# Per-unit weight loads on the sync queue, paced against the first batch chunk's embedding gathers

A Trainium2 kernel in raw Bass, reviewed for correctness before it was run.

## The reference

~~~python
import numpy as np
import jax
import jax.numpy as jnp
def _softmax(x, axis=-1):
    return jax.nn.softmax(x, axis=axis)
def _gelu(x):
    return jax.nn.gelu(x, approximate=True)
def _silu(x):
    return jax.nn.silu(x)
def _sigmoid(x):
    return jax.nn.sigmoid(x)
def _layernorm(x, axis=-1, eps=1e-05):
    m = jnp.mean(x, axis=axis, keepdims=True)
    v = jnp.var(x, axis=axis, keepdims=True)
    return (x - m) / jnp.sqrt(v + eps)
def _scatter_add(tgt, idx, src, axis=0):
    return tgt.at[idx].add(src)
def _segment_sum(src, seg, n):
    return jax.ops.segment_sum(src, seg, n)
kernel_name = 'mk_dlrm_tower_d1_rec_r8_cc7332'
def setup_inputs(seed: int=0):
    np.random.seed(seed)
    _w = jnp.asarray
    def _rec_inputs():
        import jax
        import jax.numpy as jnp
        _tk = jax.random.key(seed)
        dense_ctx = jax.random.normal(jax.random.fold_in(_tk, 190), (512, 16), jnp.float32)
        ids = jnp.stack([jax.random.randint(jax.random.fold_in(_tk, 200 + f), (512,), 0, v, jnp.int32) for f, v in enumerate([125000, 1000, 12500, 1000, 1250, 12500, 12500, 1000, 12500, 125000, 1250, 1250, 12500, 1250, 1000, 1000, 1250, 125000, 12500, 1000, 1000, 1250, 1250, 12500, 12500, 1250, 1000, 1000, 1000, 1000, 1250, 1000])], axis=1)
        tbl_0 = 0.05 * jax.random.normal(jax.random.fold_in(_tk, 500 + 0), (125000, 64), jnp.float32)
        tbl_1 = 0.05 * jax.random.normal(jax.random.fold_in(_tk, 500 + 1), (1000, 64), jnp.float32)
        tbl_2 = 0.05 * jax.random.normal(jax.random.fold_in(_tk, 500 + 2), (12500, 64), jnp.float32)
        tbl_3 = 0.05 * jax.random.normal(jax.random.fold_in(_tk, 500 + 3), (1000, 64), jnp.float32)
        tbl_4 = 0.05 * jax.random.normal(jax.random.fold_in(_tk, 500 + 4), (1250, 64), jnp.float32)
        tbl_5 = 0.05 * jax.random.normal(jax.random.fold_in(_tk, 500 + 5), (12500, 64), jnp.float32)
        tbl_6 = 0.05 * jax.random.normal(jax.random.fold_in(_tk, 500 + 6), (12500, 64), jnp.float32)
        tbl_7 = 0.05 * jax.random.normal(jax.random.fold_in(_tk, 500 + 7), (1000, 64), jnp.float32)
        tbl_8 = 0.05 * jax.random.normal(jax.random.fold_in(_tk, 500 + 8), (12500, 64), jnp.float32)
        tbl_9 = 0.05 * jax.random.normal(jax.random.fold_in(_tk, 500 + 9), (125000, 64), jnp.float32)
        tbl_10 = 0.05 * jax.random.normal(jax.random.fold_in(_tk, 500 + 10), (1250, 64), jnp.float32)
        tbl_11 = 0.05 * jax.random.normal(jax.random.fold_in(_tk, 500 + 11), (1250, 64), jnp.float32)
        tbl_12 = 0.05 * jax.random.normal(jax.random.fold_in(_tk, 500 + 12), (12500, 64), jnp.float32)
        tbl_13 = 0.05 * jax.random.normal(jax.random.fold_in(_tk, 500 + 13), (1250, 64), jnp.float32)
        tbl_14 = 0.05 * jax.random.normal(jax.random.fold_in(_tk, 500 + 14), (1000, 64), jnp.float32)
        tbl_15 = 0.05 * jax.random.normal(jax.random.fold_in(_tk, 500 + 15), (1000, 64), jnp.float32)
        tbl_16 = 0.05 * jax.random.normal(jax.random.fold_in(_tk, 500 + 16), (1250, 64), jnp.float32)
        tbl_17 = 0.05 * jax.random.normal(jax.random.fold_in(_tk, 500 + 17), (125000, 64), jnp.float32)
        tbl_18 = 0.05 * jax.random.normal(jax.random.fold_in(_tk, 500 + 18), (12500, 64), jnp.float32)
        tbl_19 = 0.05 * jax.random.normal(jax.random.fold_in(_tk, 500 + 19), (1000, 64), jnp.float32)
        tbl_20 = 0.05 * jax.random.normal(jax.random.fold_in(_tk, 500 + 20), (1000, 64), jnp.float32)
        tbl_21 = 0.05 * jax.random.normal(jax.random.fold_in(_tk, 500 + 21), (1250, 64), jnp.float32)
        tbl_22 = 0.05 * jax.random.normal(jax.random.fold_in(_tk, 500 + 22), (1250, 64), jnp.float32)
        tbl_23 = 0.05 * jax.random.normal(jax.random.fold_in(_tk, 500 + 23), (12500, 64), jnp.float32)
        tbl_24 = 0.05 * jax.random.normal(jax.random.fold_in(_tk, 500 + 24), (12500, 64), jnp.float32)
        tbl_25 = 0.05 * jax.random.normal(jax.random.fold_in(_tk, 500 + 25), (1250, 64), jnp.float32)
        tbl_26 = 0.05 * jax.random.normal(jax.random.fold_in(_tk, 500 + 26), (1000, 64), jnp.float32)
        tbl_27 = 0.05 * jax.random.normal(jax.random.fold_in(_tk, 500 + 27), (1000, 64), jnp.float32)
        tbl_28 = 0.05 * jax.random.normal(jax.random.fold_in(_tk, 500 + 28), (1000, 64), jnp.float32)
        tbl_29 = 0.05 * jax.random.normal(jax.random.fold_in(_tk, 500 + 29), (1000, 64), jnp.float32)
        tbl_30 = 0.05 * jax.random.normal(jax.random.fold_in(_tk, 500 + 30), (1250, 64), jnp.float32)
        tbl_31 = 0.05 * jax.random.normal(jax.random.fold_in(_tk, 500 + 31), (1000, 64), jnp.float32)
        _rk = jax.random.fold_in(_tk, 7)
        W_top1 = 0.0441942 * jax.random.normal(jax.random.fold_in(_tk, 801), (512, 512), jnp.float32)
        W_top2 = 0.0441942 * jax.random.normal(jax.random.fold_in(_tk, 802), (512, 256), jnp.float32)
        W_top3 = 0.0625 * jax.random.normal(jax.random.fold_in(_tk, 803), (256, 1), jnp.float32)
        b_top1 = jnp.zeros((512,), jnp.float32)
        b_top2 = jnp.zeros((256,), jnp.float32)
        return (dense_ctx, ids, tbl_0, tbl_1, tbl_2, tbl_3, tbl_4, tbl_5, tbl_6, tbl_7, tbl_8, tbl_9, tbl_10, tbl_11, tbl_12, tbl_13, tbl_14, tbl_15, tbl_16, tbl_17, tbl_18, tbl_19, tbl_20, tbl_21, tbl_22, tbl_23, tbl_24, tbl_25, tbl_26, tbl_27, tbl_28, tbl_29, tbl_30, tbl_31, W_top1, b_top1, W_top2, b_top2, W_top3)
    dense_ctx, ids, tbl_0, tbl_1, tbl_2, tbl_3, tbl_4, tbl_5, tbl_6, tbl_7, tbl_8, tbl_9, tbl_10, tbl_11, tbl_12, tbl_13, tbl_14, tbl_15, tbl_16, tbl_17, tbl_18, tbl_19, tbl_20, tbl_21, tbl_22, tbl_23, tbl_24, tbl_25, tbl_26, tbl_27, tbl_28, tbl_29, tbl_30, tbl_31, W_top1, b_top1, W_top2, b_top2, W_top3 = _rec_inputs()
    def _L0_rec_setup():
        import jax, jax.numpy as jnp
        import numpy as np
        FIELDS = 32
        EMBED = 64
        BATCH = 1024
        PAIR = FIELDS * (FIELDS - 1) // 2
        def _pair_ids(fields):
            pairs = np.array([(i, j) for i in range(fields - 1) for j in range(i + 1, fields)], dtype=np.int32)
            return (jnp.asarray(pairs[:, 0]), jnp.asarray(pairs[:, 1]))
        key = jax.random.key(seed)
        k1, k2 = jax.random.split(key)
        inputs = jax.random.normal(k1, (BATCH, FIELDS, EMBED), dtype=jnp.float32)
        w = 0.05 * jax.random.normal(k2, (PAIR, EMBED, EMBED), dtype=jnp.float32)
        return {'inputs': inputs, 'w': w}
    _L0_rec_all = _L0_rec_setup()
    _L0_rec_in = {k: v for k, v in _L0_rec_all.items() if k in ('w',)}
    del _L0_rec_all
    return {'dense_ctx': dense_ctx, 'ids': ids, 'tbl_0': tbl_0, 'tbl_1': tbl_1, 'tbl_2': tbl_2, 'tbl_3': tbl_3, 'tbl_4': tbl_4, 'tbl_5': tbl_5, 'tbl_6': tbl_6, 'tbl_7': tbl_7, 'tbl_8': tbl_8, 'tbl_9': tbl_9, 'tbl_10': tbl_10, 'tbl_11': tbl_11, 'tbl_12': tbl_12, 'tbl_13': tbl_13, 'tbl_14': tbl_14, 'tbl_15': tbl_15, 'tbl_16': tbl_16, 'tbl_17': tbl_17, 'tbl_18': tbl_18, 'tbl_19': tbl_19, 'tbl_20': tbl_20, 'tbl_21': tbl_21, 'tbl_22': tbl_22, 'tbl_23': tbl_23, 'tbl_24': tbl_24, 'tbl_25': tbl_25, 'tbl_26': tbl_26, 'tbl_27': tbl_27, 'tbl_28': tbl_28, 'tbl_29': tbl_29, 'tbl_30': tbl_30, 'tbl_31': tbl_31, 'W_top1': W_top1, 'b_top1': b_top1, 'W_top2': W_top2, 'b_top2': b_top2, 'W_top3': W_top3, 'L0_rec_w': _L0_rec_in['w']}
def reference(dense_ctx, ids, tbl_0, tbl_1, tbl_2, tbl_3, tbl_4, tbl_5, tbl_6, tbl_7, tbl_8, tbl_9, tbl_10, tbl_11, tbl_12, tbl_13, tbl_14, tbl_15, tbl_16, tbl_17, tbl_18, tbl_19, tbl_20, tbl_21, tbl_22, tbl_23, tbl_24, tbl_25, tbl_26, tbl_27, tbl_28, tbl_29, tbl_30, tbl_31, W_top1, b_top1, W_top2, b_top2, W_top3, L0_rec_w):
    import jax
    import jax.numpy as jnp
    def _L0_rec_ref(inputs, w):
        import jax, jax.numpy as jnp
        import numpy as np
        FIELDS = 32
        EMBED = 64
        BATCH = 1024
        PAIR = FIELDS * (FIELDS - 1) // 2
        def _pair_ids(fields):
            pairs = np.array([(i, j) for i in range(fields - 1) for j in range(i + 1, fields)], dtype=np.int32)
            return (jnp.asarray(pairs[:, 0]), jnp.asarray(pairs[:, 1]))
        ids_x, ids_y = _pair_ids(FIELDS)
        p = inputs[:, ids_x, :]
        q = inputs[:, ids_y, :]
        pw = jnp.einsum('bpi,pij->bpj', p, w)
        out = jnp.einsum('bpj,bpj->bp', pw, q)
        return out
    e = jnp.stack([tbl_0[ids[:, 0]], tbl_1[ids[:, 1]], tbl_2[ids[:, 2]], tbl_3[ids[:, 3]], tbl_4[ids[:, 4]], tbl_5[ids[:, 5]], tbl_6[ids[:, 6]], tbl_7[ids[:, 7]], tbl_8[ids[:, 8]], tbl_9[ids[:, 9]], tbl_10[ids[:, 10]], tbl_11[ids[:, 11]], tbl_12[ids[:, 12]], tbl_13[ids[:, 13]], tbl_14[ids[:, 14]], tbl_15[ids[:, 15]], tbl_16[ids[:, 16]], tbl_17[ids[:, 17]], tbl_18[ids[:, 18]], tbl_19[ids[:, 19]], tbl_20[ids[:, 20]], tbl_21[ids[:, 21]], tbl_22[ids[:, 22]], tbl_23[ids[:, 23]], tbl_24[ids[:, 24]], tbl_25[ids[:, 25]], tbl_26[ids[:, 26]], tbl_27[ids[:, 27]], tbl_28[ids[:, 28]], tbl_29[ids[:, 29]], tbl_30[ids[:, 30]], tbl_31[ids[:, 31]]], axis=1)
    z = _L0_rec_ref(e, L0_rec_w)
    z = z.reshape(z.shape[0], -1)
    h = jnp.concatenate([z, dense_ctx], axis=1)
    h = jnp.maximum(h @ W_top1 + b_top1, 0.0)
    h = jnp.maximum(h @ W_top2 + b_top2, 0.0)
    y = h @ W_top3
    return y
_drawn_inputs = setup_inputs
def setup_inputs(seed=0):
    import zlib
    import numpy as np
    out = dict(_drawn_inputs(seed))
    spreads = {'b_top1': (0.0, 0.1), 'b_top2': (0.0, 0.1)}
    factors = {'tbl_0': 6.385,
     'tbl_1': 6.276,
     'tbl_2': 6.088,
     'tbl_3': 6.251,
     'tbl_4': 4.962,
     'tbl_5': 6.122,
     'tbl_6': 5.944,
     'tbl_7': 5.289,
     'tbl_8': 5.962,
     'tbl_9': 5.735,
     'tbl_10': 6.242,
     'tbl_11': 5.129,
     'tbl_12': 5.207,
     'tbl_13': 5.271,
     'tbl_14': 5.662,
     'tbl_15': 5.547,
     'tbl_16': 5.424,
     'tbl_17': 6.175,
     'tbl_18': 5.146,
     'tbl_19': 5.368,
     'tbl_20': 5.792,
     'tbl_21': 5.583,
     'tbl_22': 5.76,
     'tbl_23': 6.19,
     'tbl_24': 6.027,
     'tbl_25': 5.515,
     'tbl_26': 5.587,
     'tbl_27': 6.062,
     'tbl_28': 5.813,
     'tbl_29': 5.884,
     'tbl_30': 5.893,
     'tbl_31': 5.97}
    for name, (base, spread) in spreads.items():
        noise = np.random.default_rng([zlib.crc32(name.encode()), seed]).standard_normal(out[name].shape)
        drawn = base * np.exp(spread * noise) if base else spread * noise
        out[name] = jnp.asarray(drawn.astype(out[name].dtype))
    for name, factor in factors.items():
        out[name] = (out[name] * factor).astype(out[name].dtype)
    return out
~~~

## The kernel before

This version passed the check below.

~~~python
from contextlib import ExitStack
import numpy as np
import concourse.bass as bass
from concourse import mybir
F32 = mybir.dt.float32
I32 = mybir.dt.int32
U32 = mybir.dt.uint32
ALU = mybir.AluOpType
ACT = mybir.ActivationFunctionType
AXIS = mybir.AxisListType
P = 128
FIELDS = 32
EMB = 64
BATCH = 512
BCH = BATCH // P
DENSE = 16
H1, H2 = 512, 256
N1, N2 = H1 // P, H2 // P
KP = FIELDS // 2
UNITS = []
for _j in range(KP // 4):
    for _k in range(4 * _j, 4 * _j + 4):
        UNITS += [("four", _k, 4 * _m) for _m in range(_j)]
        if _k % 4 >= 2:
            UNITS.append(("a" if _k % 4 == 2 else "b", _k, 4 * _j))
NU = len(UNITS)
NS = BCH * NU
TURNED = [2, 3, 4, 6, 9, 10, 11, 12, 15, 16, 19, 20, 21, 23, 24, 28]
SUMMED = [u for u in range(NU) if u not in TURNED]
NT, NA = len(TURNED), len(SUMMED)
ZCH = 4
ZA = 2
ZU = NA // ZA
Z_ORDER = [z for z in range(ZCH) if z != ZA - 1] + [ZA - 1]
assert NU == 32 and NT == 16 and all(UNITS[u][0] == "four" for u in TURNED)
assert ZCH * P == FIELDS * (FIELDS - 1) // 2 + DENSE
BY_VECTOR = [{0: 3, 4: 10, 5: 10, 7: 14, 10: 19, 12: 25, 13: 29}, {2: 6, 4: 9, 6: 12, 7: 17, 10: 19, 12: 22}, {1: 6, 4: 9, 5: 11, 8: 16, 10: 20, 12: 23, 14: 27}, {0: 4}]
BY_POOL = (2, 3, 4, 6, 7, 8, 9, 10, 11, 12, 15)
def step_a(a):
    return a // NA * NU + SUMMED[a % NA]
def step_b(b):
    return b // NT * NU + TURNED[b % NT]
def row_summer(b):
    if b // NT == BCH - 1 and b % NT in BY_POOL:
        return "pool"
    return "dve" if b % NT in BY_VECTOR[b // NT] else "act"
def rows_done(b, engine):
    return sum(row_summer(v) == engine for v in range(b + 1))
def slot_of(u, bank, slot):
    kind, k, m = UNITS[u]
    if kind == "four":
        return k, m + slot, False
    if kind == "a":
        d = m + 1 - bank
        return [(k, m, False), (k, m + 1, False), (k - 1, m, False), (d, d, True)][slot]
    d = m + 2 + bank
    return (d, d, True) if slot == 3 else (k, m + slot, False)
def z_row(u, bank, slot, r):
    if u in TURNED:
        b = TURNED.index(u)
        return (ZA + b // 8) * P + b % 8 * 16 + 8 * bank + 2 * slot + r
    a = SUMMED.index(u)
    return a // ZU * P + 32 * (2 * bank + slot % 2) + 2 * (2 * (a % ZU) + slot // 2) + r
UR = 3
PR = 6
RB = 6
SB = 4
WCH = 16
WU = NU // WCH
W_EARLY = 3
ROWS_LATE = 4
MULTS = {"four": 1, "a": 3, "b": 2}
def mults(t):
    return sum(MULTS[UNITS[v % NU][0]] for v in range(t + 1))
def first(c, k):
    return c * NU + next(u for u in range(NU) if any(k in slot_of(u, b, s)[:2] for b in range(2) for s in range(4)))
XN = [1, 4, 4, 4]
GROUPS = [(0, k, 1) for k in range(KP)] + [(c, k, XN[c]) for c in range(1, BCH) for k in range(0, KP, XN[c])]
NG = len(GROUPS)
AHEAD = [4, 3, 9, 9]
MLP_AT = {'z': 4, 'l1a': 7, 'l1b': 12, 'l2': 17, 'l3': 24}
USERS = [(max(-1, first(c, k) - AHEAD[c]), "x", g) for g, (c, k, _) in enumerate(GROUPS)]
USERS += [((c + 1) * NU + at, what, c) for c in range(BCH) for what, at in MLP_AT.items()
          if c < BCH - 1 or what != "l1b"]
USERS.sort(key=lambda v: (min(v[0], NS), v[1] != "x", v[0], v[2]))
TURNS = {t: [v[1:] for v in USERS if v[0] == t] for t in range(-1, NS)}
PLACE = {v[1:]: i for i, v in enumerate(USERS)}
GROUP_OF = {(c, k + i): g for g, (c, k, n) in enumerate(GROUPS) for i in range(n)}
SUMS_LATE = 3
SUMS = {min(NS, step_a(SB * i + SB - 1) + SUMS_LATE): i for i in range(BCH * NA // SB)}
def dlrm_tower(nc, tables, ids, w, dense, w1, b1, w2, b2, w3, ident, out):
    with ExitStack() as ctx:
        def sb(name, shape, dt=F32):
            return ctx.enter_context(nc.sbuf_tensor(name, shape, dt))
        def ps(name, shape):
            return ctx.enter_context(nc.psum_tensor(name, shape, F32))
        def sem(name):
            return ctx.enter_context(nc.semaphore(name))
        idx = sb("idx", [P, BCH, FIELDS], I32)
        identity = sb("identity", [P, P])
        emb = sb("emb", [P, BCH, FIELDS, EMB])
        eT = sb("eT", [P, KP, BATCH])
        ws = sb("ws", [P, NU, 4, P])
        prod = sb("prod", [P, PR, 2, 4, P])
        turned = sb("turned", [P, RB, 2 * 4 * 2, EMB])
        zB = sb("zB", [P, 2, NT * 16])
        select = sb("select", [P, 64])
        zT = sb("zT", [P, ZCH, BATCH])
        w1s = sb("w1s", [P, ZCH, H1])
        w2s = sb("w2s", [P, N1, H2])
        w3s = sb("w3s", [P, N2])
        b1s = sb("b1s", [P, N1])
        b2s = sb("b2s", [P, N2])
        h1 = sb("h1", [P, N1, P])
        h2 = sb("h2", [P, N2, P])
        y = sb("y", [1, BATCH])
        pu = ps("pu", [P, UR, 2, 4, P])
        pt = ps("pt", [P, 4, P])
        pz = ps("pz", [P, ZA, P])
        s_idx = sem("idx_in")
        s_ident = sem("identity_in")
        s_emb = [sem(f"emb_in{i}") for i in range(BCH * KP)]
        s_w = [sem(f"w_in{i}") for i in range(WCH)]
        s_dense = sem("dense_in")
        s_mlp = sem("mlp_in")
        zeroed = sem("select_zeroed")
        selected = sem("select_ready")
        xt_ready = sem("transposed")
        zt_ready = sem("z_transposed")
        pt_read = sem("pt_read")
        rows_act = sem("rows_by_scalar")
        rows_dve = sem("rows_by_vector")
        halved = sem("halved_by_gpsimd")
        rows_pool = sem("rows_by_gpsimd")
        u_ready = sem("u_ready")
        mult_done = sem("mult_done")
        sum_done = sem("sum_done")
        z_out = sem("z_in_sbuf")
        h1_ready = sem("h1_ready")
        h1_dve = sem("h1_by_vector")
        h2_ready = sem("h2_ready")
        h2_dve = sem("h2_by_vector")
        y_ready = sem("y_ready")
        stored = sem("stored")
        block = ctx.enter_context(nc.Block())
        last = BCH - 1
        Z_EARLY = step_a(last * NA + NA - ZU - 1) + 3
        def cols(c):
            return slice(c * P, (c + 1) * P)
        def by_vector(c, n, of):
            return c == last and n >= of // 2
        def l1_out(c, n):
            if c < last or n == 0:
                return pt[:, n, :]
            return pu[:, (NS + 1) % UR, 0, 0, :] if n == 1 else pu[:, NS % UR, n - 2, 0, :]
        def l2_out(c, n):
            return pu[:, (NS + 1) % UR, 1, 0, :] if by_vector(c, n, N2) else pt[:, n, :]
        @block.sync
        def _(sp):
            sp.dma_start(idx[:], ids).then_inc(s_idx, 16)
            sp.dma_start(identity[:], ident).then_inc(s_ident, 16)
            for i in range(WCH):
                if i >= W_EARLY:
                    sp.wait_ge(s_emb[i - W_EARLY], 16 * 2)
                sp.dma_start(ws[:, WU * i:WU * (i + 1), :, :], w[:, WU * i:WU * (i + 1), :, :]).then_inc(s_w[i], 16)
            sp.dma_start(zT[:, 0:ZA, :], dense).then_inc(s_dense, 16)
            sp.dma_start(w1s[:], w1).then_inc(s_mlp, 16)
            sp.dma_start(w2s[:], w2).then_inc(s_mlp, 16)
            sp.dma_start(w3s[:], w3).then_inc(s_mlp, 16)
            sp.dma_start(b1s[:], b1).then_inc(s_mlp, 16)
            sp.dma_start(b2s[:], b2).then_inc(s_mlp, 16)
            sp.wait_ge(pt_read, len(USERS))
            sp.dma_start(out, y[:]).then_inc(stored, 16)
            sp.wait_ge(stored, 16)
        @block.gpsimd
        def _(pool):
            pool.wait_ge(s_idx, 16)
            for c in range(BCH):
                for x in range(FIELDS):
                    if c:
                        pool.wait_ge(u_ready, (c - 1) * NU + x + 1)
                    nc.gpsimd.indirect_dma_start(
                        out=emb[:, c, x, :], out_offset=None, in_=tables[x],
                        in_offset=bass.IndirectOffsetOnAxis(ap=idx[:, c, x:x + 1].bitcast(U32), axis=0),
                    ).then_inc(s_emb[c * KP + x // 2], 16)
            for b in range(last * NT, BCH * NT):
                if row_summer(b) == "pool":
                    pool.wait_ge(mult_done, mults(step_b(b)))
                    pool.wait_ge(zt_ready, last - 1)
                    halves = rows_done(b - 1, "pool") * 5
                    t = turned[:, b % RB, :, :]
                    for i in range(5):
                        n = EMB >> i + 1
                        if i:
                            pool.wait_ge(halved, halves + i)
                        nc.gpsimd.tensor_tensor(t[:, :, 0:n], t[:, :, 0:n], t[:, :, n:2 * n], ALU.add).then_inc(halved, 1)
                    pool.wait_ge(halved, halves + 5)
                    z = zB[:, last % 2, b % NT * 16:b % NT * 16 + 16]
                    nc.gpsimd.tensor_tensor(z, t[:, :, 0], t[:, :, 1], ALU.add).then_inc(rows_pool, 1)
        @block.scalar
        def _(act):
            def copy_x(g):
                c, k, n = GROUPS[g]
                act.wait_ge(xt_ready, g + 1)
                nc.scalar.copy(eT[:, k:k + n, cols(c)], pt[:, 0:n, :]).then_inc(pt_read, 1)
            def row_sums(b):
                act.wait_ge(mult_done, mults(step_b(b)))
                if b >= 2 * NT:
                    act.wait_ge(zt_ready, b // NT - 1)
                for v in range(16):
                    t = turned[:, b % RB, v, :]
                    i = nc.scalar.activation(t, t, ACT.Copy, accum_out=zB[:, b // NT % 2, b % NT * 16 + v:b % NT * 16 + v + 1])
                i.then_inc(rows_act, 1)
            def copy_z(c):
                act.wait_ge(zt_ready, c + 1)
                nc.scalar.copy(zT[:, ZA:ZCH, cols(c)], pt[:, 0:ZCH - ZA, :]).then_inc(pt_read, 1)
            def layer1(c, half):
                act.wait_ge(h1_ready, 2 * c + half + 1)
                act.wait_ge(s_mlp, 16 * 5)
                if c:
                    act.wait_ge(h2_ready, c)
                for n in range(2 * half, 2 * half + 2):
                    i = nc.scalar.activation(h1[:, n, :], l1_out(c, n), ACT.Relu, bias=b1s[:, n:n + 1])
                i.then_inc(pt_read, 1)
            def layer2(c):
                act.wait_ge(h2_ready, c + 1)
                if c:
                    act.wait_ge(y_ready, c)
                for n in range(N2):
                    if not by_vector(c, n, N2):
                        i = nc.scalar.activation(h2[:, n, :], l2_out(c, n), ACT.Relu, bias=b2s[:, n:n + 1])
                i.then_inc(pt_read, 1)
            def layer3(c):
                act.wait_ge(y_ready, c + 1)
                nc.scalar.copy(y[:, cols(c)], pt[0:1, 0, :]).then_inc(pt_read, 1)
            def through_pt(what, v):
                if what == "x":
                    copy_x(v)
                elif what == "z":
                    copy_z(v)
                elif what == "l1a":
                    layer1(v, 0)
                elif what == "l1b":
                    layer1(v, 1)
                elif what == "l2":
                    layer2(v)
                else:
                    layer3(v)
            for t in range(-1, NS + ROWS_LATE):
                for user in TURNS.get(t, ()):
                    through_pt(*user)
                for b in range(BCH * NT):
                    if step_b(b) == t - ROWS_LATE and row_summer(b) == "act":
                        row_sums(b)
            copy_z(last)
            layer1(last, 0)
            layer2(last)
            layer3(last)
        @block.vector
        def _(dve):
            nc.vector.memset(select[:], 0.0).then_inc(zeroed, 1)
            dve.wait_ge(zeroed, 1)
            nc.vector.memset(select[0:EMB, 30:31], 1.0).then_inc(selected, 1)
            nc.vector.memset(select[EMB:P, 31:32], 1.0).then_inc(selected, 1)
            def multiply(t):
                c, i = divmod(t, NU)
                kind, k, m = UNITS[i]
                u = pu[:, t % UR, :, :, :]
                dve.wait_ge(u_ready, t + 1)
                if i in TURNED:
                    b = c * NT + TURNED.index(i)
                    if b >= RB:
                        dve.wait_ge(rows_act, rows_done(b - RB, "act"))
                        dve.wait_ge(rows_dve, rows_done(b - RB, "dve"))
                        if rows_done(b - RB, "pool"):
                            dve.wait_ge(rows_pool, rows_done(b - RB, "pool"))
                    for f in range(m, m + 4):
                        dve.wait_ge(s_emb[c * KP + f], 16 * 2)
                    e = emb[:, c:c + 1, 2 * m:2 * m + 8, :].rearrange("p o f i -> p o (f i)").broadcast_to([P, 2, 4 * P])
                    nc.vector.tensor_tensor(turned[:, b % RB, :, :].rearrange("p (x f) i -> p x (f i)", x=2),
                                            u.rearrange("p x s i -> p x (s i)"), e, ALU.mult).then_inc(mult_done, 1)
                    return
                a = c * NA + SUMMED.index(i)
                p = prod[:, a % PR, :, :, :]
                dve.wait_ge(pt_read, PLACE["x", GROUP_OF[c, k]] + 1)
                if a >= PR:
                    dve.wait_ge(sum_done, a - PR + 1)
                def part(banks, slots, m0, m1):
                    e = eT[:, m0:m1, cols(c)].rearrange("p (o s) b -> p o s b", o=1)
                    e = e.broadcast_to([P, banks.stop - banks.start, slots.stop - slots.start, P])
                    nc.vector.tensor_tensor(p[:, banks, slots, :], u[:, banks, slots, :], e,
                                            ALU.mult).then_inc(mult_done, 1)
                if kind == "four":
                    part(slice(0, 2), slice(0, 4), m, m + 4)
                elif kind == "a":
                    part(slice(0, 2), slice(0, 2), m, m + 2)
                    part(slice(0, 1), slice(2, 4), m, m + 2)
                    part(slice(1, 2), slice(2, 4), m, m + 1)
                else:
                    part(slice(0, 2), slice(0, 3), m, m + 3)
                    nc.vector.tensor_tensor(p[:, :, 3, :], u[:, :, 3, :], eT[:, m + 2:m + 4, cols(c)],
                                            ALU.mult).then_inc(mult_done, 1)
            def row_sums(b):
                dve.wait_ge(mult_done, mults(step_b(b)))
                if b >= 2 * NT:
                    dve.wait_ge(zt_ready, b // NT - 1)
                nc.vector.tensor_reduce(zB[:, b // NT % 2, b % NT * 16:b % NT * 16 + 16], turned[:, b % RB, :, :],
                                        axis=AXIS.X, op=ALU.add).then_inc(rows_dve, 1)
            def z_rows(c, z0, z1):
                dve.wait_ge(s_dense, 16)
                dve.wait_ge(sum_done, c * NA + z1 * ZU)
                nc.vector.tensor_tensor(zT[:, z0:z1, cols(c)], pz[:, z0:z1, :], zT[:, z0:z1, cols(c)],
                                        ALU.add).then_inc(z_out, 1)
            for t in range(NS):
                multiply(t)
                for b in range(BCH * NT):
                    if row_summer(b) == "dve" and t == b // NT * NU + BY_VECTOR[b // NT][b % NT]:
                        row_sums(b)
                if t > NU and t % NU == 3:
                    z_rows(t // NU - 1, 0, ZA)
                if t == Z_EARLY:
                    z_rows(last, 0, ZA - 1)
            z_rows(last, ZA - 1, ZA)
            dve.wait_ge(h1_ready, 2 * BCH)
            for n in range(N1 // 2, N1):
                nc.vector.tensor_scalar(h1[:, n, :], l1_out(last, n), b1s[:, n:n + 1], 0.0, ALU.add,
                                        ALU.max).then_inc(h1_dve, 1)
            dve.wait_ge(h2_ready, BCH)
            for n in range(N2 // 2, N2):
                nc.vector.tensor_scalar(h2[:, n, :], l2_out(last, n), b2s[:, n:n + 1], 0.0, ALU.add,
                                        ALU.max).then_inc(h2_dve, 1)
        @block.tensor
        def _(pe):
            def pt_free(what, v):
                if PLACE[what, v]:
                    pe.wait_ge(pt_read, PLACE[what, v])
            def transpose_x(g):
                c, k, n = GROUPS[g]
                pt_free("x", g)
                for i in range(n):
                    pe.wait_ge(s_emb[c * KP + k + i], 16 * 2)
                    mm = nc.tensor.transpose(pt[:, i, :], emb[:, c, 2 * (k + i):2 * (k + i) + 2, :].rearrange("p f e -> p (f e)"),
                                             identity[:])
                mm.then_inc(xt_ready, 1)
            def transpose_z(c):
                pt_free("z", c)
                pe.wait_ge(rows_act, rows_done(c * NT + NT - 1, "act"))
                pe.wait_ge(rows_dve, rows_done(c * NT + NT - 1, "dve"))
                if c == last:
                    pe.wait_ge(rows_pool, rows_done(c * NT + NT - 1, "pool"))
                for i in range(ZCH - ZA):
                    mm = nc.tensor.transpose(pt[:, i, :], zB[:, c % 2, i * P:(i + 1) * P], identity[:])
                mm.then_inc(zt_ready, 1)
            def products(t):
                c, u = divmod(t, NU)
                if c == 0 and u % WU == 0:
                    pe.wait_ge(s_w[u // WU], 16)
                pe.wait_ge(pt_read, PLACE["x", GROUP_OF[c, UNITS[u][1]]] + 1)
                if t >= UR:
                    pe.wait_ge(mult_done, mults(t - UR))
                if u in TURNED:
                    for bank in range(2):
                        rows = slice(EMB * bank, EMB * (bank + 1))
                        i = nc.tensor.matmul(pu[:, t % UR, bank, :, :], eT[rows, UNITS[u][1], cols(c)], ws[rows, u, :, :],
                                             start=True, stop=True)
                    i.then_inc(u_ready, 1)
                    return
                for slot in range(4):
                    for bank in range(2):
                        k = slot_of(u, bank, slot)[0]
                        rows = slice(EMB * bank, EMB * (bank + 1))
                        i = nc.tensor.matmul(pu[:, t % UR, bank, slot, :], ws[rows, u, slot, :], eT[rows, k, cols(c)],
                                             start=True, stop=True)
                i.then_inc(u_ready, 1)
            def sums(a):
                c, i = divmod(a, NA)
                pe.wait_ge(mult_done, mults(step_a(a)))
                if i == 0 and c:
                    pe.wait_ge(z_out, c)
                if c == last and i == NA - ZU:
                    pe.wait_ge(z_out, BCH)
                for turn in range(2):
                    q = 2 * (i % ZU) + turn
                    for bank in range(2):
                        for v in range(2):
                            g = 2 * bank + v
                            mm = nc.tensor.matmul(pz[32 * g:32 * g + 32, i // ZU, :], select[:, 30 - 2 * q:62 - 2 * q],
                                                  prod[:, a % PR, bank, 2 * turn + v, :], start=(q == 0), stop=(q == 15))
                mm.then_inc(sum_done, 1)
            def layer1(c, ns, zs):
                for n in ns:
                    for z in zs:
                        i = nc.tensor.matmul(l1_out(c, n), w1s[:, z, n * P:(n + 1) * P], zT[:, z, cols(c)],
                                             start=(z == Z_ORDER[0]), stop=(z == Z_ORDER[-1]))
                    if z == Z_ORDER[-1] and n % 2:
                        i.then_inc(h1_ready, 1)
            def layer2(c):
                for n in range(N2):
                    for i in range(N1):
                        if by_vector(c, i, N1):
                            pe.wait_ge(h1_dve, i - 1)
                        else:
                            pe.wait_ge(pt_read, PLACE["l1a" if i < 2 else "l1b", c] + 1)
                        mm = nc.tensor.matmul(l2_out(c, n), w2s[:, i, n * P:(n + 1) * P], h1[:, i, :],
                                              start=(i == 0), stop=(i == N1 - 1))
                mm.then_inc(h2_ready, 1)
            def layer3(c):
                for i in range(N2):
                    if by_vector(c, i, N2):
                        pe.wait_ge(h2_dve, i)
                    else:
                        pe.wait_ge(pt_read, PLACE["l2", c] + 1)
                    mm = nc.tensor.matmul(pt[0:1, 0, :], w3s[:, i:i + 1], h2[:, i, :], start=(i == 0), stop=(i == N2 - 1))
                mm.then_inc(y_ready, 1)
            def through_pt(what, v):
                if what == "x":
                    transpose_x(v)
                elif what == "z":
                    transpose_z(v)
                elif what == "l1a":
                    pt_free("l1a", v)
                    pe.wait_ge(s_mlp, 16 * 5)
                    pe.wait_ge(z_out, v + 1)
                    layer1(v, (0, 1), Z_ORDER)
                elif what == "l1b":
                    pt_free("l1b", v)
                    layer1(v, (2, 3), Z_ORDER)
                elif what == "l2":
                    pt_free("l2", v)
                    layer2(v)
                else:
                    pt_free("l3", v)
                    layer3(v)
            def sums_of(i):
                for a in range(SB * i, SB * i + SB):
                    sums(a)
            pe.wait_ge(s_ident, 16)
            pe.wait_ge(selected, 2)
            for user in TURNS[-1]:
                through_pt(*user)
            for t in range(NS):
                products(t)
                for user in TURNS[t]:
                    through_pt(*user)
                if t in SUMS:
                    sums_of(SUMS[t])
            transpose_z(last)
            pe.wait_ge(z_out, BCH)
            pt_free("l1a", last)
            pe.wait_ge(mult_done, mults(NS - 2))
            layer1(last, range(N1), Z_ORDER[:-1])
            sums_of(BCH * NA // SB - 1)
            pe.wait_ge(z_out, BCH + 1)
            layer1(last, range(N1), Z_ORDER[-1:])
            through_pt("l2", last)
            through_pt("l3", last)
def kernel(**inputs):
    import concourse.bacc as bacc
    from concourse.bass_utils import run_bass_kernel_spmd
    w = np.asarray(inputs["L0_rec_w"])
    pair = {}
    for i in range(FIELDS - 1):
        for j in range(i + 1, FIELDS):
            pair[i, j] = len(pair)
    w_blocks = np.zeros((2, EMB, NU, 4, 2, EMB), np.float32)
    rows = np.zeros(ZCH * P, np.int64)
    dense_rows = []
    for u in range(NU):
        for slot in range(4):
            for bank in range(2):
                k, m, same = slot_of(u, bank, slot)
                for r in range(2):
                    row = z_row(u, bank, slot, r)
                    if same and r == bank:
                        rows[row] = len(pair) + len(dense_rows)
                        dense_rows.append(row)
                        continue
                    fields = (2 * k, 2 * k + 1) if same else (2 * m + r, 2 * k + bank)
                    block = w[pair[fields]]
                    w_blocks[bank, :, u, slot, r, :] = block if same and bank == 0 else block.T
                    rows[row] = pair[fields]
    w1 = np.asarray(inputs["W_top1"])[rows].reshape(ZCH, P, H1).transpose(1, 0, 2)
    dense = np.zeros((ZA * P, BATCH), np.float32)
    dense[dense_rows] = np.asarray(inputs["dense_ctx"]).T
    dense = dense.reshape(ZA, P, BATCH).transpose(1, 0, 2)
    arrays = {
        "ids": np.asarray(inputs["ids"]).reshape(BCH, P, FIELDS).transpose(1, 0, 2),
        "w": w_blocks.reshape(P, NU, 4, P),
        "dense": dense,
        "w1": w1,
        "b1": np.asarray(inputs["b_top1"]).reshape(N1, P).T,
        "w2": np.asarray(inputs["W_top2"]).reshape(N1, P, H2).transpose(1, 0, 2),
        "b2": np.asarray(inputs["b_top2"]).reshape(N2, P).T,
        "w3": np.asarray(inputs["W_top3"]).reshape(N2, P).T,
        "ident": np.eye(P, dtype=np.float32),
    }
    for f in range(FIELDS):
        arrays[f"tbl_{f}"] = np.asarray(inputs[f"tbl_{f}"])
    arrays = {f"in_{k}": np.ascontiguousarray(v) for k, v in arrays.items()}
    nc = bacc.Bacc("TRN2", target_bir_lowering=False, num_devices=1)
    aps = {k[3:]: nc.dram_tensor(k, v.shape, mybir.dt.from_np(v.dtype), kind="ExternalInput").ap()
           for k, v in arrays.items()}
    out = nc.dram_tensor("out_y", (BATCH, 1), F32, kind="ExternalOutput").ap()
    dlrm_tower(nc, [aps[f"tbl_{f}"] for f in range(FIELDS)], aps["ids"], aps["w"], aps["dense"],
               aps["w1"], aps["b1"], aps["w2"], aps["b2"], aps["w3"], aps["ident"],
               out.rearrange("b o -> o b"))
    r = run_bass_kernel_spmd(nc, [arrays], core_ids=[0])
    return r.results[0]["out_y"]
~~~

## The change

The pairwise weights `ws` are now loaded as 32 transfers, one per unit, each with its own semaphore, so that the first products can start once a single 256 KiB unit has landed. Four loads go out at once. Each later load is released when one more embedding gather of the first chunk has arrived, so weights and gathers share the DMA engines evenly. The dense features and the MLP weights are held back until the last gather of the first chunk is in.

~~~diff
--- before.py
+++ after.py
@@ -64,11 +64,10 @@
 UR = 3
 PR = 6
 RB = 6
 SB = 4
-WCH = 16
-WU = NU // WCH
-W_EARLY = 3
+W_AT_ONCE = 4
+W_LAG = 1
 ROWS_LATE = 4
 MULTS = {"four": 1, "a": 3, "b": 2}
 def mults(t):
     return sum(MULTS[UNITS[v % NU][0]] for v in range(t + 1))
@@ -119,9 +118,9 @@
         pz = ps("pz", [P, ZA, P])
         s_idx = sem("idx_in")
         s_ident = sem("identity_in")
         s_emb = [sem(f"emb_in{i}") for i in range(BCH * KP)]
-        s_w = [sem(f"w_in{i}") for i in range(WCH)]
+        s_w = [sem(f"w_in{i}") for i in range(NU)]
         s_dense = sem("dense_in")
         s_mlp = sem("mlp_in")
         zeroed = sem("select_zeroed")
         selected = sem("select_ready")
@@ -158,12 +157,14 @@
         @block.sync
         def _(sp):
             sp.dma_start(idx[:], ids).then_inc(s_idx, 16)
             sp.dma_start(identity[:], ident).then_inc(s_ident, 16)
-            for i in range(WCH):
-                if i >= W_EARLY:
-                    sp.wait_ge(s_emb[i - W_EARLY], 16 * 2)
-                sp.dma_start(ws[:, WU * i:WU * (i + 1), :, :], w[:, WU * i:WU * (i + 1), :, :]).then_inc(s_w[i], 16)
+            for u in range(NU):
+                if u >= W_AT_ONCE:
+                    g = u - W_AT_ONCE + W_LAG
+                    sp.wait_ge(s_emb[g // 2], 16 * (g % 2 + 1))
+                sp.dma_start(ws[:, u, :, :], w[:, u, :, :]).then_inc(s_w[u], 16)
+            sp.wait_ge(s_emb[KP - 1], 16 * 2)
             sp.dma_start(zT[:, 0:ZA, :], dense).then_inc(s_dense, 16)
             sp.dma_start(w1s[:], w1).then_inc(s_mlp, 16)
             sp.dma_start(w2s[:], w2).then_inc(s_mlp, 16)
             sp.dma_start(w3s[:], w3).then_inc(s_mlp, 16)
@@ -352,10 +353,10 @@
                     mm = nc.tensor.transpose(pt[:, i, :], zB[:, c % 2, i * P:(i + 1) * P], identity[:])
                 mm.then_inc(zt_ready, 1)
             def products(t):
                 c, u = divmod(t, NU)
-                if c == 0 and u % WU == 0:
-                    pe.wait_ge(s_w[u // WU], 16)
+                if c == 0:
+                    pe.wait_ge(s_w[u], 16)
                 pe.wait_ge(pt_read, PLACE["x", GROUP_OF[c, UNITS[u][1]]] + 1)
                 if t >= UR:
                     pe.wait_ge(mult_done, mults(t - UR))
                 if u in TURNED:
~~~

## The check

The check is the build for the chip, then a run in the instruction-level simulator with its race detector on. The run must end, and the outputs must be finite and agree with the reference within bounds. The ways it can end:

A. it passes
B. a data race: two accesses to the same memory (SBUF, PSUM or DRAM) that nothing orders, a PSUM bank conflict among them
C. a semaphore race: a wait that different increments can meet, or an increment or clear that is not ordered with a wait and can change what the wait sees
D. deadlock or hang: instructions wait on each other for ever, whether the build finds the cycle, the simulator stops, or the run times out
E. NaN or inf turns up in an output or on the way
F. wrong values: finite, but they differ from the reference by more than the check allows
G. a read of memory that was never written or still holds another tile's data, or an access out of bounds
H. the build refuses the kernel: no space, an operand or instruction that the hardware rules do not allow, or a check of the builder such as low-precision accumulation
I. the chip stops the program with an error

## The review, before the run

**Weight buffer `ws`.** The only writer is the sync queue, with one DMA per unit: `ws[:, u, :, :]` from `w[:, u, :, :]`. Both sides are `[128, 4, 128]` fp32, and the 32 slices are disjoint and cover the tensor. The reader is `products`, now behind `if c == 0: pe.wait_ge(s_w[u], 16)`. In chunk 0, `t = u` takes every value 0..31, so each semaphore gets one increment of 16 and one wait for 16. Chunks 1 to 3 read the same slices later in PE program order. No slice is rewritten. Safe.

**Deadlock.** The sync engine now waits on `s_emb[0]` to `s_emb[14]`, and on `s_emb[KP - 1]` before `dense`. All of these belong to chunk 0. Its gathers wait only on `s_idx`, because the `u_ready` wait sits under `if c:`. The index load is issued before any of the new waits. PE needs `s_w[u]`, which needs only chunk-0 gathers, so no cycle forms. The highest `g` is 31 - 4 + 1 = 28, giving index 14, which is in range.

**Dense and MLP loads.** They start later, but their readers still wait: `dve.wait_ge(s_dense, 16)`, and `s_mlp` at 80 for five DMAs. Nothing in chunk 0 that releases the sync engine depends on them. Safe.

**Semaphore budget.** There are 64 `s_emb`, 32 `s_w` and 23 others, 119 in all against 103 before. The chip has 256. Some may be reserved, which leaves a small build risk.

**Pacing waits on `s_emb`.** This is the place that deserves the least trust. The line is `sp.wait_ge(s_emb[g // 2], 16 * (g % 2 + 1))`. Each `s_emb[k]` is raised by two gathers, fields 2k and 2k+1, each with `.then_inc(s_emb[c * KP + x // 2], 16)`. Every wait in the old version asked for `16 * 2`, the full total, so completion order did not matter.

The new line asks for different values:
- u = 4: g = 1, `s_emb[0]` at 32. This is the full total.
- u = 5: g = 2, `s_emb[1]` at 16. This is half the total.
- u = 6: g = 3, `s_emb[1]` at 32.
- u = 31: g = 28, `s_emb[14]` at 16.

The odd values of u from 5 to 31 therefore make 14 waits at half the total.

Pool issues the gathers of fields 2 and 3 back to back in chunk 0, with no wait between them. Both are in flight together. The Trainium skill's page "DMA: Bandwidth & Descriptors" says that DMAs through one queue are not ordered at completion. It also says that a shared semaphore's intermediate value can be filled by a later DMA's early engine completions.

So 16 on `s_emb[1]` can come from field 2, from field 3, or from parts of both. No line orders one increment before the other ahead of this wait.

The numerical consequence is nil. The released DMA writes `ws` and reads nothing from `emb`, and PE and DVE still wait for 32 before reading `emb`. A wrong value or a data race is therefore not expected. The check, however, runs a race detector, and a wait that either of two unordered increments can meet is a semaphore race whether or not data depends on it. It would pass only if the detector treats gathers on the one Pool queue as completing in order. The old code, with a separate semaphore per pair and full-total waits throughout, gives no support for that.

**Other intermediate waits.** `mult_done`, `pt_read`, `sum_done`, `halved` and `h1_dve` are each raised by a single compute engine in program order, and the diff does not touch them.

**PSUM, layouts, numerics.** `pu`, `pt` and `pz`, the start/stop flags and the host-side weight packing are unchanged. SBUF shapes are also unchanged, so there is no new space demand and no new uninitialised read.

Chances: A 0.24, B 0.02, C 0.67, D 0.01, E 0.005, F 0.01, G 0.005, H 0.035, I 0.005.

Forecast: C

## The result

The version failed with a semaphore race.

~~~text
SemaphoreRace: SP (I-61) waits for semaphore $103 emb_in1 >= 16, which can be met by Pool (I-135) (incremented it to 16) and also by Pool (I-138) (incremented it to 32): on hardware the wait may pass after either.
~~~

## The repair

A later version passed the same check. Against the failing version:

~~~diff
--- before.py
+++ after.py
@@ -160,8 +160,7 @@
             sp.dma_start(identity[:], ident).then_inc(s_ident, 16)
             for u in range(NU):
                 if u >= W_AT_ONCE:
-                    g = u - W_AT_ONCE + W_LAG
-                    sp.wait_ge(s_emb[g // 2], 16 * (g % 2 + 1))
+                    sp.wait_ge(s_emb[(u - W_AT_ONCE) // 2 + W_LAG], 16 * 2)
                 sp.dma_start(ws[:, u, :, :], w[:, u, :, :]).then_inc(s_w[u], 16)
             sp.wait_ge(s_emb[KP - 1], 16 * 2)
             sp.dma_start(zT[:, 0:ZA, :], dense).then_inc(s_dense, 16)
~~~

## Why

The fault is the pacing wait in the sync block: `sp.wait_ge(s_emb[g // 2], 16 * (g % 2 + 1))`, with `g = u - W_AT_ONCE + W_LAG`.

Each chunk-0 semaphore `s_emb[k]` receives two increments of 16, from the gathers of fields 2k and 2k+1, through `.then_inc(s_emb[c * KP + x // 2], 16)`. It therefore ends at 32. A wait for 32 is met only when both gathers have finished. A wait for 16 can be met by either of them.

The loop goes as follows:
- u = 4 gives g = 1, so `s_emb[0]` is waited on at 32, the full total.
- u = 5 gives g = 2, so `s_emb[1]` is waited on at 16, half the total.

The wait at u = 5 is the first half-total wait in SP order. It is also the only SP wait on `s_emb[1]` at 16, so it is the `emb_in1 >= 16` of the message.

`s_emb[1]` is raised only by the chunk-0 gathers x = 2 and x = 3. The two Pool instructions in the message, one bringing the value to 16 and the other to 32, are that pair. Pool issues them with no wait between them, since the `u_ready` wait stands under `if c:`. Both can be in flight together, and neither completion is ordered before the other.

The Trainium skill's page "DMA: Bandwidth & Descriptors" says that completion is not ordered within a queue. It adds that with two DMAs in flight on one semaphore, a later one's increments can fill an earlier one's count. The formula takes 16 to mean that one more gather has arrived. No line says which of the two it is, and by that page parts of both can make up the count.

The same fault sits in every odd u from 5 to 31, which makes 14 waits. The message names one. That the other 13 would also be reported is not run.

The repair replaces the two lines with `sp.wait_ge(s_emb[(u - W_AT_ONCE) // 2 + W_LAG], 16 * 2)`. Now u = 4 and u = 5 both wait for `s_emb[1]` at 32, and u = 30 and u = 31 for `s_emb[14]` at 32. Every wait asks for the full total, which has one meaning in whatever order the gathers finish. This removes the ambiguity itself; it does not merely quiet the check.

The price is coarser pacing: two weight loads are released per pair of gathers. `W_LAG` now counts pairs, so some loads can start later. Unit 4 used to need fields 0 and 1, and now needs fields 2 and 3. What this costs in time is not shown.

Other lines of the change stay as they were in the repaired version, which passed, and have no part in the fault:
- the 32 semaphores in `s_w`;
- the wait `pe.wait_ge(s_w[u], 16)` under `if c == 0:`;
- the hold `sp.wait_ge(s_emb[KP - 1], 16 * 2)` before `dense`.

The passing versions also wait on intermediate values of `mult_done` and `pt_read`, each raised by one compute engine. So intermediate waits as such are not refused. Two unordered increments that can each meet the wait are the trouble.

One gather semaphore per field would keep the per-gather pacing. It needs 64 more semaphores than the 119 in use if done in all four chunks, or 16 more in the first chunk alone, and changes to the other `s_emb` waits. It is not run.

## On a chip

On a chip the wait could pass after either gather, or on a mix of the two gathers' engine increments, as the skill's page on DMA bandwidth and descriptors describes for a shared semaphore. By the code, the output would not suffer: the load it releases only copies `w` into `ws`, and every reader of `emb` still waits for 32. The harm is limited to when a weight load starts; no chip run is shown.

## The review in hindsight

The forecast was right and named both the line and the mechanism.

The deciding step was to tabulate the new wait by trip: "u = 5: g = 2, `s_emb[1]` at 16. This is half the total." That was set beside the two increments per semaphore and the observation that "Both are in flight together." The tool's message names that same semaphore and value.

Separating the numerical effect from the ordering fault also mattered. The review found no data depending on the half-total wait and still did not take that as a reason to pass.

Two reservations it kept are settled by the runs. The detector does not treat gathers on the one Pool queue as completing in order. The semaphore count of 119 is no build problem, since the repaired version keeps it and passed.

## What to carry to other kernels

When a change turns a wait for a semaphore's full total into a wait for part of it, list which increments feed that semaphore and ask whether anything orders their completions. Two DMAs issued back to back on one queue are not ordered at completion, so a partial count does not say which of them has landed, or that either has landed in full. This holds for pacing waits too: the check refused this wait although no data depended on it. Wait for the full total, or give each transfer in flight its own semaphore.
